# A change to a kernel

A Trainium2 kernel in raw Bass. Each change is traced through the code before it is run; then its result is given, and at the end why.

## The inputs

From the reference program:

~~~python
kernel_name = 'mk_adj_preln_d1_adj_r2_890202'
_drawn_inputs = setup_inputs
def setup_inputs(seed: int=0):
    np.random.seed(seed)
    _w = jnp.asarray
    def _rec_inputs():
        import jax
        import jax.numpy as jnp
        _gk = jax.random.key(seed)
        x = -0.0005207 + 1.001 * jax.random.normal(jax.random.fold_in(_gk, 1), (8192, 128), jnp.float32)
        _a = jax.random.bernoulli(jax.random.fold_in(_gk, 2), 0.000976562, (8192, 8192))
        _a = jnp.logical_or(_a, jnp.swapaxes(_a, -1, -2))
        _a = jnp.logical_or(_a, jnp.eye(8192, dtype=bool))
        _af = _a.astype(jnp.float32)
        _af = _af * jax.random.uniform(jax.random.fold_in(_gk, 3), (8192, 8192), jnp.float32, 0.05, 1)
        adj = _af
        return (x, adj)
    x, adj = _rec_inputs()
    def _L0_gnn_setup():
        import jax, jax.numpy as jnp
        import numpy as np
        N = 8192
        IN_DIM = 128
        OUT_DIM = 128
        def _message(X, A, W):
            deg = jnp.sum(A, axis=1, keepdims=True)
            A_norm = A / jnp.where(deg > 0, deg, 1.0)
            return A_norm @ X @ W
        key = jax.random.key(seed)
        k1, k2, k3, k4 = jax.random.split(key, 4)
        X = jax.random.normal(k1, (N, IN_DIM), dtype=jnp.float32)
        A = jax.random.uniform(k2, (N, N), dtype=jnp.float32)
        W_in = jax.random.normal(k3, (IN_DIM, OUT_DIM), dtype=jnp.float32) / np.sqrt(IN_DIM)
        W_out = jax.random.normal(k4, (IN_DIM, OUT_DIM), dtype=jnp.float32) / np.sqrt(IN_DIM)
        return {'X': X, 'A': A, 'W_in': W_in, 'W_out': W_out}
    _L0_gnn_all = _L0_gnn_setup()
    _L0_gnn_in = {k: v for k, v in _L0_gnn_all.items() if k in ('W_in', 'W_out')}
    del _L0_gnn_all
    return {'x': x, 'adj': adj, 'L0_gnn_W_in': _L0_gnn_in['W_in'], 'L0_gnn_W_out': _L0_gnn_in['W_out']}
def setup_inputs(seed=0):
    import zlib
    import numpy as np
    out = dict(_drawn_inputs(seed))
    spreads = {}
    factors = {}
    for name, (base, spread) in spreads.items():
        noise = np.random.default_rng([zlib.crc32(name.encode()), seed]).standard_normal(out[name].shape)
        drawn = base * np.exp(spread * noise) if base else spread * noise
        out[name] = jnp.asarray(drawn.astype(out[name].dtype))
    for name, factor in factors.items():
        out[name] = (out[name] * factor).astype(out[name].dtype)
    return out
~~~

## The kernel

This version passes the check below. Lines that stand in the diff are not repeated here, as marked.

~~~python
from contextlib import ExitStack
# ... lines 2 to 7 stand in the diff
    F32R = mybir.dt.float32r
    ALU = mybir.AluOpType
    ACT = mybir.ActivationFunctionType
    AX = mybir.AxisListType
    N, D = x.shape
    Q = 4
# ... lines 14 to 28 stand in the diff
            return ctx.enter_context(nc.sbuf_tensor(name, shape, dt))
        def pb(name):
# ... lines 31 to 37 stand in the diff
        w_in_sb = sb("w_in_sb", [P, D])
        w_out_sb = sb("w_out_sb", [P, D])
# ... lines 40 to 52 stand in the diff
        var_eps = sb("var_eps", [P, TILES])
        std = sb("std", [P, TILES])
        rstd = sb("rstd", [P, TILES])
        tmp = sb("tmp", [P, Q])
        tmp2 = sb("tmp2", [P, Q])
# ... lines 58 to 70 stand in the diff
        chunk_var = sem("chunk_var")
        chunk_std = sem("chunk_std")
        chunk_norm = sem("chunk_norm")
        chunk_hi = sem("chunk_hi")
# ... lines 75 to 82 stand in the diff
        col_used = sem("col_used")
        acc2_added = sem("acc2_added")
        out1_copied = sem("out1_copied")
        proj_ready = sem("proj_ready")
# ... lines 87 to 122 stand in the diff
            pool.wait_ge(ident_zeroed, 1)
# ... lines 124 to 268 stand in the diff
                dve.wait_ge(h_step, H_STEPS * c + 2 * Q)
                nc.vector.tensor_scalar(var_eps[:, tiles], mean_var[:, tiles, 1], LN_EPS, None,
                                        ALU.add).then_inc(chunk_var, 1)
            def chunk_normalise(c):
                tiles = slice(Q * c, Q * c + Q)
                dve.wait_ge(chunk_std, c + 1)
                steps = N_STEPS * c
                nc.vector.reciprocal(rstd[:, tiles], std[:, tiles]).then_inc(norm_step, 1)
                dve.wait_ge(norm_step, steps + 1)
                nc.vector.tensor_tensor(tmp[:, :], rstd[:, tiles], rstd[:, tiles], ALU.mult).then_inc(norm_step, 1)
                dve.wait_ge(norm_step, steps + 2)
                nc.vector.tensor_tensor(tmp2[:, :], tmp[:, :], var_eps[:, tiles], ALU.mult).then_inc(norm_step, 1)
                dve.wait_ge(norm_step, steps + 3)
                nc.vector.tensor_scalar(tmp[:, :], tmp2[:, :], -0.5, 1.5, ALU.mult, ALU.add).then_inc(norm_step, 1)
                dve.wait_ge(norm_step, steps + 4)
# ... lines 284 to 290 stand in the diff
                tiles = slice(Q * c, Q * c + Q)
                dve.wait_ge(chunk_hi, c + 1)
# ... lines 293 to 300 stand in the diff
                                        ALU.add).then_inc(acc2_added, 1)
            def guard(deg, step, count):
                nc.vector.tensor_scalar(tmp[:, :], deg, 0.0, None, ALU.max).then_inc(step, 1)
                dve.wait_ge(step, count + 1)
                nc.vector.scalar_tensor_tensor(tmp2[:, :], deg, 0.0, tmp[:, :], ALU.is_le, ALU.add).then_inc(step, 1)
                dve.wait_ge(step, count + 2)
                nc.vector.reciprocal(rdeg[:, :], tmp2[:, :]).then_inc(step, 1)
                dve.wait_ge(step, count + 3)
# ... lines 309 to 366 stand in the diff
            add_out2(LAST, BLOCKS - 1)
            finish_chunk(BLOCKS - 2, LAST + BLOCKS - 2)
            finish_rows(LAST, LAST + BLOCKS - 1)
            finish_chunk(BLOCKS - 1, LAST + BLOCKS)
def kernel(**inputs):
    import numpy as _np
    import concourse.bacc as _bacc
    from concourse import mybir as _mybir
    from concourse.bass_utils import run_bass_kernel_spmd as _run
    nc = _bacc.Bacc("TRN2", target_bir_lowering=False, num_devices=1)
    arrays, args = {}, []
    for name in ("x", "adj", "L0_gnn_W_in", "L0_gnn_W_out"):
        a = _np.ascontiguousarray(inputs[name])
        arrays[f"in_{name}"] = a
        args.append(nc.dram_tensor(f"in_{name}", a.shape, _mybir.dt.from_np(a.dtype), kind="ExternalInput").ap())
    shape = inputs["x"].shape
    args.append(nc.dram_tensor("out_0", shape, _mybir.dt.float32, kind="ExternalOutput").ap())
    gnn_layer_kernel(nc, *args)
    r = _run(nc, [arrays], core_ids=[0])
    return r.results[0]["out_0"]
~~~

## The check

Each version is built for the chip and then run in the instruction-level simulator with its race detector on. The run must end, and the outputs must be finite and agree with the reference within bounds. A version can fail by a data race, a semaphore race, a deadlock, NaN or inf, wrong values, a read of memory that it has not written, or a refusal by the build. The simulator fills memory that was never written with NaN and refuses most reads of bytes that still belong to an earlier tile. The race detector takes semaphore waits and drains, with what follows from them, as order. Queue order serves between TensorE's matmuls and transposes, except in the row-tile case below; on another engine it does not order a compute instruction's write after an earlier compute instruction's read, whatever the distance. It also counts as data races, when nothing orders them, two engines on one PSUM bank and 32-partition quadrant, reads included; two matmuls from different row tiles of one tiling mode into one bank and quadrant; and two Pool instructions in which different Q7 cores both read or both write the same 16 partitions, the cores being counted from each operand's start partition. A wait on an engine's compute instruction covers its earlier compute instructions. Most reads of SBUF or PSUM bytes last written under another tensor's name are refused, padding included.

## Change 1, to the kernel above

~~~diff
--- before.py
+++ after.py
@@ -2,6 +2,7 @@
 import concourse.bass as bass
 from concourse import mybir
 P = 128
+S = 32
 LN_EPS = 1e-5
 def gnn_layer_kernel(nc: bass.Bass, x: bass.AP, adj: bass.AP, w_in: bass.AP, w_out: bass.AP, out: bass.AP):
     F32 = mybir.dt.float32
@@ -14,15 +15,23 @@
     BW = Q * P
     PANELS = N // BW
     BLOCKS = N // BW
+    PAIRS = BLOCKS // 2
     TILES = N // P
-    UP = Q * BLOCKS
-    RAW = 4
+    UNITS = Q * BLOCKS
+    HALF = UNITS // 2
+    PAIR = 2 * Q
+    BUFS = 2
     RING = 4
     AHEAD = 2
-    assert D == P and PANELS == BLOCKS and BLOCKS % RAW == 0 and UP % RING == 0
-    x_tiles = x.rearrange("(t p) d -> p t d", p=P)
-    out_tiles = out.rearrange("(t p) d -> p t d", p=P)
-    adj_panels = adj.rearrange("(n q p) c -> n p q c", q=Q, p=P)
+    LAST = PANELS - 1
+    H_STEPS = 2 * Q
+    N_STEPS = 5
+    assert D == P and PANELS == BLOCKS and PAIRS % BUFS == 0 and UNITS % RING == 0
+    x_chunks = x.rearrange("(k p c) d -> k p (c d)", p=P, c=Q)
+    out_chunks = out.rearrange("(k p c) d -> k p (c d)", p=P, c=Q)
+    adj_panels = adj.rearrange("(n p c) j -> n p c j", p=P, c=Q)
+    adj_squares = adj.rearrange("(n i r) j -> n r i j", i=BW // S, r=S)
+    y_dram = nc.dram_tensor("y_rows", [PANELS, P, Q * D], F32, kind="Internal").ap()
     ctx = ExitStack()
     with ctx:
         def sb(name, shape, dt=F32):
@@ -31,7 +40,6 @@
             return ctx.enter_context(nc.psum_tensor(name, [P, BW], F32))
         def sem(name):
             return ctx.enter_context(nc.semaphore(name))
-        xy = sb("xy", [P, TILES, D])
         h_hi = sb("h_hi", [P, TILES, D], F32R)
         h_lo = sb("h_lo", [P, TILES, D], F32R)
         acc2 = sb("acc2", [P, N])
@@ -40,13 +48,18 @@
         ident = sb("ident", [P, P])
         colsum = sb("colsum", [P, TILES, PANELS])
         rowsum = sb("rowsum", [P, Q, BLOCKS])
-        raw = sb("raw", [P, RAW, Q, BW])
+        even = sb("even", [P, BUFS, Q, BW])
+        odd = sb("odd", [P, BUFS, Q, BW])
+        squares = sb("squares", [P, BUFS, BW // S, P])
+        col_t = sb("col_t", [P, 2, BW])
         row_hi = sb("row_hi", [P, RING, BW], F32R)
         row_lo = sb("row_lo", [P, RING, BW], F32R)
         col_hi = sb("col_hi", [P, RING, BW], F32R)
         col_lo = sb("col_lo", [P, RING, BW], F32R)
         hp_hi = sb("hp_hi", [P, Q, D], F32R)
         hp_lo = sb("hp_lo", [P, Q, D], F32R)
+        chunk = sb("chunk", [P, 2, Q, D])
+        rows = sb("rows", [P, Q, D])
         out1_sb = sb("out1_sb", [P, BW])
         stats = sb("stats", [P, Q, 6])
         mean_var = sb("mean_var", [P, TILES, 2])
@@ -58,13 +71,20 @@
         row_deg = sb("row_deg", [P, Q])
         col_deg = sb("col_deg", [P, Q])
         rdeg = sb("rdeg", [P, Q])
-        tr = [pb(f"tr{i}") for i in range(RING)]
+        norm = out1_sb[:, :].rearrange("p (q d) -> p q d", q=Q)
+        tr = [pb("tr0"), pb("tr1")]
         out2 = [pb("out2a"), pb("out2b")]
         out1 = pb("out1")
         proj = pb("proj")
-        x_loaded = [sem(f"x_loaded{c}") for c in range(BLOCKS)]
+        x_loaded = [sem("x_loaded0"), sem("x_loaded1")]
         w_loaded = sem("w_loaded")
-        raw_loaded = [sem(f"raw_loaded{r}") for r in range(RAW)]
+        even_loaded = [sem("even_loaded0"), sem("even_loaded1")]
+        odd_loaded = [sem("odd_loaded0"), sem("odd_loaded1")]
+        squares_loaded = [sem("squares_loaded0"), sem("squares_loaded1")]
+        rows_loaded = sem("rows_loaded")
+        y_stored = sem("y_stored")
+        y_loaded = [sem("y_loaded0"), sem("y_loaded1")]
+        out_stored = [sem("out_stored0"), sem("out_stored1")]
         ident_zeroed = sem("ident_zeroed")
         ident_ready = sem("ident_ready")
         acc2_zeroed = sem("acc2_zeroed")
@@ -75,8 +95,10 @@
         chunk_h = sem("chunk_h")
         hp_copied = sem("hp_copied")
         transposed = sem("transposed")
+        col_t_done = sem("col_t_done")
         row_hi_done = sem("row_hi_done")
-        row_lo_done = sem("row_lo_done")
+        row_lo_dve = sem("row_lo_dve")
+        row_lo_pool = sem("row_lo_pool")
         col_hi_done = sem("col_hi_done")
         col_lo_done = sem("col_lo_done")
         row_used = sem("row_used")
@@ -87,36 +109,55 @@
         proj_used = sem("proj_used")
         rowsum_read = sem("rowsum_read")
         h_step, norm_step, row_step, col_step = sem("h_step"), sem("norm_step"), sem("row_step"), sem("col_step")
-        out_stored = sem("out_stored")
-        norm = out1_sb[:, :].rearrange("p (q d) -> p q d", q=Q)
         block = ctx.enter_context(nc.Block())
         def wait(eng, semaphore, value):
             if not isinstance(value, int) or value > 0:
                 eng.wait_ge(semaphore, value)
-        LAST = PANELS - 1
-        H_STEPS = 2 * Q
-        N_STEPS = 5
+        def first_panel(p):
+            return isinstance(p, int) and p == 0
+        def on_pool(p, k):
+            return first_panel(p) or k % 2 == 1
+        def row_lo_count(p, k):
+            if first_panel(p):
+                return 0, k + 1
+            return HALF * (p + 1) + (k + 2) // 2, HALF * (p + 1) + (k + 1) // 2
+        def loads_of_slot(p, m):
+            return PAIRS // BUFS * p + m // BUFS + 1
+        def row_tile(k):
+            source = even if k % PAIR < Q else odd
+            return source[:, k // PAIR % BUFS, k % Q, :]
+        def col_tile(k):
+            return 2 * (k // PAIR) + k % 2, k % PAIR // 2
+        def tile_columns(cols, c):
+            return cols.rearrange("p (i c) -> p c i", c=Q)[:, c]
         @block.sync
         def _(sp):
-            def load_x(c):
-                sp.dma_start(xy[:, Q * c:Q * c + Q, :], x_tiles[:, Q * c:Q * c + Q, :]).then_inc(x_loaded[c], 16)
-            def load_blocks(p):
-                for b in range(BLOCKS):
-                    wait(sp, transposed, UP * p + Q * (b - RAW + 1))
-                    wait(sp, row_lo_done, UP * p + Q * (b - RAW + 1))
-                    if isinstance(p, int) and p == 0 and b + 2 < BLOCKS:
-                        load_x(b + 2)
-                    src = adj_panels[p] if isinstance(p, int) else adj_panels[bass.ds(p, 1)].rearrange("a p q c -> (a p) q c")
-                    sp.dma_start(raw[:, b % RAW], src[:, :, BW * b:BW * b + BW]).then_inc(raw_loaded[b % RAW], 16)
-            load_x(0)
-            load_x(1)
-            load_blocks(0)
+            def load_pairs(p):
+                for m in range(PAIRS):
+                    slot = m % BUFS
+                    transposes, even_rows, odd_rows = (
+                        count if isinstance(count, int) else sp.snap(count)
+                        for count in (HALF * p + Q * (m - BUFS + 1), row_lo_count(p, PAIR * (m - BUFS) + Q - 1)[1],
+                                      row_lo_count(p, PAIR * (m - BUFS) + PAIR - 1)[1]))
+                    col = 2 * m * BW
+                    if not first_panel(p):
+                        sp.wait_ge(row_lo_dve, even_rows)
+                    wait(sp, row_lo_pool, even_rows)
+                    wait(sp, transposed, transposes)
+                    sp.dma_start(even[:, slot], adj_panels[p][:, :, col:col + BW]).then_inc(even_loaded[slot], 16)
+                    wait(sp, col_t_done, transposes)
+                    for a in range(Q):
+                        quad = col + BW + P * a
+                        sp.dma_start(squares[S * a:S * a + S, slot], adj_squares[p][:, :, quad:quad + P]
+                                     ).then_inc(squares_loaded[slot], 16)
+                    if not first_panel(p):
+                        sp.wait_ge(row_lo_dve, odd_rows)
+                    wait(sp, row_lo_pool, odd_rows)
+                    sp.dma_start(odd[:, slot], adj_panels[p][:, :, col + BW:col + 2 * BW]
+                                 ).then_inc(odd_loaded[slot], 16)
+            load_pairs(0)
             with sp.Fori(1, PANELS) as p:
-                load_blocks(p)
-            for c in range(BLOCKS):
-                sp.wait_ge(proj_used, LAST + c + 1 if c < BLOCKS - 1 else PANELS + BLOCKS)
-                sp.dma_start(out_tiles[:, Q * c:Q * c + Q, :], xy[:, Q * c:Q * c + Q, :]).then_inc(out_stored, 16)
-            sp.wait_ge(out_stored, 16 * BLOCKS)
+                load_pairs(p)
         @block.gpsimd
         def _(pool):
             nc.gpsimd.memset(ident[:, :], 0.0).then_inc(ident_zeroed, 1)
@@ -124,145 +165,202 @@
             nc.gpsimd.affine_select(out=ident[:, :], in_=ident[:, :], compare_op=ALU.not_equal, fill=1.0, base=0,
                                     pattern=[[-1, P]], channel_multiplier=1).then_inc(ident_ready, 1)
             nc.gpsimd.memset(acc2[:, :], 0.0).then_inc(acc2_zeroed, 1)
-            def copy_panel_h(p):
-                for q in range(Q):
-                    wait(pool, row_used, UP * (p - 1) + UP - Q + q + 1)
-                    pool.wait_ge(chunk_h, p + 1)
-                    nc.gpsimd.tensor_copy(hp_hi[:, q:q + 1, :], h_hi[:, bass.ds(Q * p + q, 1), :]).then_inc(hp_copied, 1)
-                    nc.gpsimd.tensor_copy(hp_lo[:, q:q + 1, :], h_lo[:, bass.ds(Q * p + q, 1), :]).then_inc(hp_copied, 1)
-            copy_panel_h(0)
+            def split_units(p):
+                for k in range(UNITS):
+                    if on_pool(p, k):
+                        pool.wait_ge(row_hi_done, UNITS * p + k + 1)
+                        nc.gpsimd.tensor_tensor(row_lo[:, k % RING, :], row_tile(k),
+                                                row_hi[:, k % RING, :].bitcast(F32), ALU.subtract
+                                                ).then_inc(row_lo_pool, 1)
+            split_units(0)
             with pool.Fori(1, PANELS) as p:
-                copy_panel_h(p)
+                split_units(p)
         @block.tensor
         def _(pe):
-            def transpose(q, b, t):
-                return nc.tensor.transpose(tr[q % RING][:, P * t:P * t + P], raw[:, b % RAW, t, P * q:P * q + P],
+            def transpose(k, t):
+                source = even[:, k // PAIR % BUFS, t, :]
+                return nc.tensor.transpose(tr[k // 2 % 2][:, P * t:P * t + P], tile_columns(source, col_tile(k)[1]),
                                            ident[:, :])
-            def wait_transpose(p, b, q):
-                wait(pe, col_lo_done, UP * p + Q * b + q - RING + 1)
-                if q == 0:
-                    pe.wait_ge(raw_loaded[b % RAW], 16 * (BLOCKS // RAW * p + b // RAW + 1))
-            def project(rhs, lhs):
-                for q in range(Q):
-                    last = nc.tensor.matmul(proj[:, P * q:P * q + P], lhs[:, P * q:P * q + P], rhs[:, :],
-                                            start=True, stop=True)
-                last.then_inc(proj_ready, 1)
+            def wait_transpose(p, k):
+                wait(pe, col_lo_done, UNITS * p + k - 3)
+                if k % PAIR == 0:
+                    pe.wait_ge(even_loaded[k // PAIR % BUFS], 16 * loads_of_slot(p, k // PAIR))
             def project_panel(p, used):
                 pe.wait_ge(out1_copied, p + 1)
                 wait(pe, proj_used, used)
-                project(w_in_sb, out1_sb)
+                for q in range(Q):
+                    last = nc.tensor.matmul(proj[:, P * q:P * q + P], out1_sb[:, P * q:P * q + P], w_in_sb[:, :],
+                                            start=True, stop=True)
+                last.then_inc(proj_ready, 1)
             def project_chunk(c, used):
                 pe.wait_ge(acc2_added, BLOCKS * LAST + c + 1)
                 pe.wait_ge(proj_used, used)
-                project(w_out_sb, acc2[:, BW * c:BW * c + BW])
-            def multiply_blocks(p, first=False, last=False):
-                for b in range(BLOCKS):
-                    if not first and b == 1:
+                for q in range(Q):
+                    last = nc.tensor.matmul(proj[:, P * q:P * q + P], tile_columns(acc2[:, BW * c:BW * c + BW], q),
+                                            w_out_sb[:, :], start=True, stop=True)
+                last.then_inc(proj_ready, 1)
+            def multiply_units(p, last=False):
+                first = first_panel(p)
+                for k in range(UNITS):
+                    unit = UNITS * p + k
+                    b, q, slot = k // Q, k % Q, k % RING
+                    if k == Q and not first:
                         project_panel(p - 1, p - 1)
-                    if last and b >= 2:
-                        project_chunk(b - 2, PANELS - 1 + b - 2)
-                    for q in range(Q):
-                        unit = UP * p + Q * b + q
-                        ahead = Q * b + q + AHEAD
-                        transposes = not last or ahead < UP
-                        if transposes:
-                            ap, ab, aq = (p, ahead // Q, ahead % Q) if ahead < UP else (p + 1, 0, ahead - UP)
-                            wait_transpose(ap, ab, aq)
-                            transpose(aq, ab, 0)
-                        pe.wait_ge(row_lo_done, unit + 1)
-                        if b == 0:
-                            pe.wait_ge(hp_copied, 2 * (Q * p + q + 1))
-                        if q == 0:
-                            wait(pe, acc2_added, BLOCKS * p + b - 1)
-                        slot = q % RING
-                        o2 = out2[b % 2][:, :]
-                        nc.tensor.matmul(o2, hp_hi[:, q, :], row_hi[:, slot, :], start=q == 0, stop=False)
-                        if transposes:
-                            transpose(aq, ab, 1)
-                        nc.tensor.matmul(o2, hp_hi[:, q, :], row_lo[:, slot, :], start=False, stop=False)
-                        if transposes:
-                            transpose(aq, ab, 2)
-                        nc.tensor.matmul(o2, hp_lo[:, q, :], row_hi[:, slot, :], start=False,
-                                         stop=q == Q - 1).then_inc(row_used, 1)
-                        if transposes:
-                            transpose(aq, ab, 3).then_inc(transposed, 1)
-                        pe.wait_ge(col_lo_done, unit + 1)
-                        if b == 0 and q == 0:
-                            wait(pe, out1_copied, p)
-                        if first and q == 0:
-                            pe.wait_ge(chunk_h, b + 1)
-                        t = Q * b + q
-                        o1 = out1[:, :]
-                        nc.tensor.matmul(o1, h_hi[:, t, :], col_hi[:, slot, :], start=t == 0, stop=False)
-                        nc.tensor.matmul(o1, h_hi[:, t, :], col_lo[:, slot, :], start=False, stop=False)
-                        nc.tensor.matmul(o1, h_lo[:, t, :], col_hi[:, slot, :], start=False,
-                                         stop=t == TILES - 1).then_inc(col_used, 1)
+                    if q == 0 and last and b >= 2:
+                        project_chunk(b - 2, LAST + b - 2)
+                    ahead = k + AHEAD
+                    transposes = k % 2 == 0 and not (last and ahead >= UNITS)
+                    if transposes:
+                        wait_transpose(*((p, ahead) if ahead < UNITS else (p + 1, ahead - UNITS)))
+                        transpose(ahead % UNITS, 0)
+                    if on_pool(p, k):
+                        pe.wait_ge(row_lo_pool, row_lo_count(p, k)[1])
+                    else:
+                        pe.wait_ge(row_lo_dve, row_lo_count(p, k)[0])
+                    if b == 0:
+                        pe.wait_ge(hp_copied, 2 * (Q * p + q + 1))
+                    if q == 0:
+                        wait(pe, acc2_added, BLOCKS * p + b - 1)
+                    o2 = out2[b % 2][:, :]
+                    nc.tensor.matmul(o2, hp_hi[:, q, :], row_hi[:, slot, :], start=q == 0, stop=False)
+                    if transposes:
+                        transpose(ahead % UNITS, 1)
+                    nc.tensor.matmul(o2, hp_hi[:, q, :], row_lo[:, slot, :], start=False, stop=False)
+                    if transposes:
+                        transpose(ahead % UNITS, 2)
+                    nc.tensor.matmul(o2, hp_lo[:, q, :], row_hi[:, slot, :], start=False,
+                                     stop=q == Q - 1).then_inc(row_used, 1)
+                    if transposes:
+                        transpose(ahead % UNITS, 3).then_inc(transposed, 1)
+                    pe.wait_ge(col_lo_done, unit + 1)
+                    if k == 0:
+                        wait(pe, out1_copied, p)
+                    c, tile = col_tile(k)
+                    t = Q * c + tile
+                    if first:
+                        pe.wait_ge(chunk_h, c + 1)
+                    o1 = out1[:, :]
+                    nc.tensor.matmul(o1, h_hi[:, t, :], col_hi[:, slot, :], start=k == 0, stop=False)
+                    nc.tensor.matmul(o1, h_hi[:, t, :], col_lo[:, slot, :], start=False, stop=False)
+                    nc.tensor.matmul(o1, h_lo[:, t, :], col_hi[:, slot, :], start=False,
+                                     stop=k == UNITS - 1).then_inc(col_used, 1)
             pe.wait_ge(ident_ready, 1)
             pe.wait_ge(w_loaded, 32)
-            for q in range(AHEAD):
-                wait_transpose(0, 0, q)
-                for t in range(Q - 1):
-                    transpose(q, 0, t)
-                transpose(q, 0, Q - 1).then_inc(transposed, 1)
-            multiply_blocks(0, first=True)
+            wait_transpose(0, 0)
+            for t in range(Q - 1):
+                transpose(0, t)
+            transpose(0, Q - 1).then_inc(transposed, 1)
+            multiply_units(0)
             with pe.Fori(1, LAST) as p:
-                multiply_blocks(p)
-            multiply_blocks(LAST, last=True)
-            project_chunk(BLOCKS - 2, PANELS - 1 + BLOCKS - 2)
-            project_panel(LAST, PANELS - 1 + BLOCKS - 1)
-            project_chunk(BLOCKS - 1, PANELS + BLOCKS - 1)
+                multiply_units(p)
+            multiply_units(LAST, last=True)
+            project_chunk(BLOCKS - 2, LAST + BLOCKS - 2)
+            project_panel(LAST, LAST + BLOCKS - 1)
+            project_chunk(BLOCKS - 1, LAST + BLOCKS)
         @block.scalar
         def _(act):
-            act.dma_start(w_in_sb[:, :], w_in).then_inc(w_loaded, 16)
-            act.dma_start(w_out_sb[:, :], w_out).then_inc(w_loaded, 16)
+            def flat(tiles):
+                return tiles.rearrange("p q d -> p (q d)")
+            def load_x(c):
+                wait(act, chunk_norm, c - 1)
+                act.dma_start(flat(chunk[:, c % 2]), x_chunks[c]).then_inc(x_loaded[c % 2], 16)
+            def load_rows(p):
+                wait(act, y_stored, 16 * p)
+                act.dma_start(flat(rows[:, :, :]), x_chunks[p]).then_inc(rows_loaded, 16)
+            def store_y(p):
+                act.wait_ge(proj_used, p + 1)
+                act.dma_start(y_dram[p], flat(rows[:, :, :])).then_inc(y_stored, 16)
+            def load_y(c):
+                wait(act, out_stored[c % 2], 16 * (c // 2))
+                act.dma_start(flat(chunk[:, c % 2]), y_dram[c]).then_inc(y_loaded[c % 2], 16)
+            def store_out(c):
+                act.wait_ge(proj_used, LAST + c + 1 if c < BLOCKS - 1 else PANELS + BLOCKS)
+                done = chunk[:, c % 2] if c < BLOCKS - 1 else rows[:, :, :]
+                act.dma_start(out_chunks[c], flat(done)).then_inc(out_stored[c % 2], 16)
             def chunk_sqrt(c):
+                tiles = slice(Q * c, Q * c + Q)
                 act.wait_ge(chunk_var, c + 1)
-                tiles = slice(Q * c, Q * c + Q)
                 nc.scalar.activation(std[:, tiles], var_eps[:, tiles], ACT.Sqrt).then_inc(chunk_std, 1)
             def chunk_relu(c):
                 act.wait_ge(chunk_norm, c + 1)
                 nc.scalar.activation(h_hi[:, Q * c:Q * c + Q, :], norm, ACT.Relu).then_inc(chunk_hi, 1)
-            def split_units(p, first=False):
-                for b in range(BLOCKS):
-                    for q in range(Q):
-                        unit = UP * p + Q * b + q
-                        slot = q % RING
-                        if q == 0:
-                            act.wait_ge(raw_loaded[b % RAW], 16 * (BLOCKS // RAW * p + b // RAW + 1))
-                        if b == 0 and q == 0:
-                            wait(act, rowsum_read, p)
-                        wait(act, row_used, unit - RING + 1)
-                        nc.scalar.activation(row_hi[:, slot, :], raw[:, b % RAW, q, :], ACT.Copy,
-                                             accum_out=rowsum[:, q, b:b + 1]).then_inc(row_hi_done, 1)
-                        act.wait_ge(transposed, unit + 1)
-                        wait(act, col_used, unit - RING + 1)
-                        t = Q * b + q
-                        nc.scalar.activation(col_hi[:, slot, :], tr[slot][:, :], ACT.Copy,
-                                             accum_out=colsum[:, t, bass.ds(p, 1)]).then_inc(col_hi_done, 1)
-                        if first and q == 1 and b + 2 < BLOCKS:
-                            chunk_sqrt(b + 2)
-                        if first and q == 2 and b + 1 < BLOCKS:
-                            chunk_relu(b + 1)
-                        if not first and b == 0 and q == 1:
-                            copy_out1(p - 1)
             def copy_out1(p):
-                act.wait_ge(col_used, UP * p + UP)
+                act.wait_ge(col_used, UNITS * p + UNITS)
                 wait(act, proj_ready, p)
                 nc.scalar.activation(out1_sb[:, :], out1[:, :], ACT.Copy).then_inc(out1_copied, 1)
-            chunk_sqrt(0)
-            chunk_relu(0)
-            chunk_sqrt(1)
-            split_units(0, first=True)
-            with act.Fori(1, PANELS) as p:
+            def split_units(p, last=False):
+                first = first_panel(p)
+                for k in range(UNITS):
+                    unit = UNITS * p + k
+                    b, q, slot, m = k // Q, k % Q, k % RING, k // PAIR
+                    if q == 0:
+                        loaded = (even_loaded, odd_loaded)[b % 2][m % BUFS]
+                        act.wait_ge(loaded, 16 * loads_of_slot(p, m))
+                    if k == 0:
+                        wait(act, rowsum_read, p)
+                    wait(act, row_used, unit - RING + 1)
+                    nc.scalar.activation(row_hi[:, slot, :], row_tile(k), ACT.Copy,
+                                         accum_out=rowsum[:, q, b:b + 1]).then_inc(row_hi_done, 1)
+                    if k % 2 == 0:
+                        act.wait_ge(transposed, HALF * p + k // 2 + 1)
+                        source = tr[k // 2 % 2][:, :]
+                    else:
+                        act.wait_ge(col_t_done, HALF * p + k // 2 + 1)
+                        source = col_t[:, k // 2 % 2, :]
+                    wait(act, col_used, unit - RING + 1)
+                    c, tile = col_tile(k)
+                    nc.scalar.activation(col_hi[:, slot, :], source, ACT.Copy,
+                                         accum_out=colsum[:, Q * c + tile, bass.ds(p, 1)]).then_inc(col_hi_done, 1)
+                    if first:
+                        if q == 0 and b + 2 < BLOCKS:
+                            if b + 4 < BLOCKS:
+                                load_x(b + 4)
+                        if q == 2 and b + 2 < BLOCKS:
+                            chunk_relu(b + 2)
+                        if q == 3 and b + 3 < BLOCKS:
+                            chunk_sqrt(b + 3)
+                    else:
+                        if k == 1:
+                            copy_out1(p - 1)
+                        if b == 3 and q == 0:
+                            store_y(p - 1)
+                        if b == 5 and q == 0:
+                            load_rows(p)
+                    if last:
+                        if b == 0 and q == 2:
+                            load_y(0)
+                            load_y(1)
+                        if b >= 3 and q == 1:
+                            store_out(b - 3)
+                        if b >= 3 and q == 3:
+                            load_y(b - 1)
+            load_x(0)
+            load_x(1)
+            act.dma_start(w_in_sb[:, :], w_in).then_inc(w_loaded, 16)
+            act.dma_start(w_out_sb[:, :], w_out).then_inc(w_loaded, 16)
+            load_rows(0)
+            for c in range(2):
+                chunk_sqrt(c)
+                chunk_relu(c)
+                load_x(c + 2)
+            chunk_sqrt(2)
+            split_units(0)
+            with act.Fori(1, LAST) as p:
                 split_units(p)
+            split_units(LAST, last=True)
             copy_out1(LAST)
+            for c in range(BLOCKS - 3, BLOCKS):
+                store_out(c)
+            act.wait_ge(out_stored[0], 16 * BLOCKS // 2)
+            act.wait_ge(out_stored[1], 16 * BLOCKS // 2)
+            act.wait_ge(y_stored, 16 * LAST)
         @block.vector
         def _(dve):
             def chunk_stats(c):
                 tiles = slice(Q * c, Q * c + Q)
-                dve.wait_ge(x_loaded[c], 16)
-                for q in range(Q):
-                    nc.vector.bn_stats(stats[:, q, :], xy[:, Q * c + q, :]).then_inc(h_step, 1)
+                dve.wait_ge(x_loaded[c % 2], 16 * (c // 2 + 1))
+                for q in range(Q):
+                    nc.vector.bn_stats(stats[:, q, :], chunk[:, c % 2, q, :]).then_inc(h_step, 1)
                 dve.wait_ge(h_step, H_STEPS * c + Q)
                 for q in range(Q):
                     nc.vector.bn_aggr(mean_var[:, Q * c + q, :], stats[:, q, :]).then_inc(h_step, 1)
@@ -284,7 +382,7 @@
                 nc.vector.tensor_tensor(tmp2[:, :], rstd[:, tiles], tmp[:, :], ALU.mult).then_inc(norm_step, 1)
                 dve.wait_ge(norm_step, steps + 5)
                 for q in range(Q):
-                    last = nc.vector.tensor_scalar(norm[:, q, :], xy[:, Q * c + q, :], mean_var[:, Q * c + q, 0:1],
+                    last = nc.vector.tensor_scalar(norm[:, q, :], chunk[:, c % 2, q, :], mean_var[:, Q * c + q, 0:1],
                                                    tmp2[:, q:q + 1], ALU.subtract, ALU.mult)
                 last.then_inc(chunk_norm, 1)
             def chunk_low(c):
@@ -293,8 +391,8 @@
                 nc.vector.scalar_tensor_tensor(h_lo[:, tiles, :], norm, 0.0, h_hi[:, tiles, :].bitcast(F32),
                                                ALU.max, ALU.subtract).then_inc(chunk_h, 1)
             def add_out2(p, b):
-                dve.wait_ge(row_used, UP * p + Q * b + Q)
-                if b == 0 and isinstance(p, int) and p == 0:
+                dve.wait_ge(row_used, UNITS * p + Q * b + Q)
+                if b == 0 and first_panel(p):
                     dve.wait_ge(acc2_zeroed, 1)
                 cols = slice(BW * b, BW * b + BW)
                 nc.vector.tensor_tensor(acc2[:, cols], out2[b % 2][:, :], acc2[:, cols],
@@ -309,58 +407,83 @@
             def sum_rows():
                 nc.vector.tensor_reduce(row_deg[:, :], rowsum[:, :, :], AX.X, ALU.add).then_inc(rowsum_read, 1)
             def finish_rows(p, uses):
+                dve.wait_ge(rows_loaded, 16 * (p + 1))
                 dve.wait_ge(rowsum_read, p + 1)
                 guard(row_deg[:, :], row_step, 3 * p)
                 dve.wait_ge(proj_ready, uses + 1)
                 for q in range(Q):
-                    tile = xy[:, bass.ds(Q * p + q, 1), :]
-                    part = proj[:, P * q:P * q + P].rearrange("p (a d) -> p a d", a=1)
-                    last = nc.vector.scalar_tensor_tensor(tile, part, rdeg[:, q:q + 1], tile, ALU.mult, ALU.add)
+                    last = nc.vector.scalar_tensor_tensor(rows[:, q, :], proj[:, P * q:P * q + P], rdeg[:, q:q + 1],
+                                                          rows[:, q, :], ALU.mult, ALU.add)
                 last.then_inc(proj_used, 1)
             def finish_chunk(c, uses):
-                dve.wait_ge(col_hi_done, UP * LAST + Q * c + Q)
+                dve.wait_ge(col_hi_done, UNITS * LAST + PAIR * (c // 2 + 1))
                 nc.vector.tensor_reduce(col_deg[:, :], colsum[:, Q * c:Q * c + Q, :], AX.X, ALU.add).then_inc(col_step, 1)
                 dve.wait_ge(col_step, 4 * c + 1)
                 guard(col_deg[:, :], col_step, 4 * c + 1)
                 dve.wait_ge(proj_ready, uses + 1)
-                dve.wait_ge(proj_used, uses)
-                for q in range(Q):
-                    tile = xy[:, Q * c + q, :]
+                if c < BLOCKS - 1:
+                    dve.wait_ge(y_loaded[c % 2], 16 * (c // 2 + 1))
+                else:
+                    dve.wait_ge(proj_used, uses)
+                for q in range(Q):
+                    tile = chunk[:, c % 2, q, :] if c < BLOCKS - 1 else rows[:, q, :]
                     last = nc.vector.scalar_tensor_tensor(tile, proj[:, P * q:P * q + P], rdeg[:, q:q + 1], tile,
                                                           ALU.mult, ALU.add)
                 last.then_inc(proj_used, 1)
-            def split_units(p, first=False, last=False):
-                for b in range(BLOCKS):
-                    for q in range(Q):
-                        unit = UP * p + Q * b + q
-                        slot = q % RING
+            def copy_h(p, q):
+                wait(dve, row_used, UNITS * p - Q + q + 1)
+                dve.wait_ge(chunk_h, p + 1)
+                nc.vector.tensor_copy(hp_hi[:, q:q + 1, :], h_hi[:, bass.ds(Q * p + q, 1), :]).then_inc(hp_copied, 1)
+                nc.vector.tensor_copy(hp_lo[:, q:q + 1, :], h_lo[:, bass.ds(Q * p + q, 1), :]).then_inc(hp_copied, 1)
+            def transpose_odd(p, k):
+                slot = k // PAIR % BUFS
+                if k % PAIR == 1:
+                    dve.wait_ge(squares_loaded[slot], 16 * Q * loads_of_slot(p, k // PAIR))
+                tile = squares[:, slot].rearrange("p i (s c) -> p c i s", c=Q)[:, col_tile(k)[1]]
+                nc.vector.transpose(col_t[:, k // 2 % 2, :].rearrange("p (t m) -> p m t", t=Q),
+                                    tile).then_inc(col_t_done, 1)
+            def split_units(p, last=False):
+                first = first_panel(p)
+                for k in range(UNITS):
+                    unit = UNITS * p + k
+                    b, q, slot = k // Q, k % Q, k % RING
+                    if k % 2 == 0:
+                        wait(dve, col_hi_done, unit - 2)
+                        wait(dve, col_lo_done, unit - 2)
+                        transpose_odd(p, k + 1)
+                    if b == 0:
+                        copy_h(p, q)
+                    if not on_pool(p, k):
                         dve.wait_ge(row_hi_done, unit + 1)
-                        nc.vector.tensor_tensor(row_lo[:, slot, :], raw[:, b % RAW, q, :],
-                                                row_hi[:, slot, :].bitcast(F32), ALU.subtract).then_inc(row_lo_done, 1)
-                        dve.wait_ge(col_hi_done, unit + 1)
-                        nc.vector.tensor_tensor(col_lo[:, slot, :], tr[slot][:, :],
-                                                col_hi[:, slot, :].bitcast(F32), ALU.subtract).then_inc(col_lo_done, 1)
-                        if q == 1 and b > 0:
-                            add_out2(p, b - 1)
-                        if q == 1 and b == 0 and not first:
-                            add_out2(p - 1, BLOCKS - 1)
-                        if first:
-                            if q == 0 and b + 2 < BLOCKS:
-                                chunk_stats(b + 2)
-                            if q == 1 and b + 1 < BLOCKS:
-                                chunk_normalise(b + 1)
-                            if q == 3 and b + 1 < BLOCKS:
-                                chunk_low(b + 1)
-                        elif b == 1 and q == 3:
-                            finish_rows(p - 1, p - 1)
-                        if last and b >= 2 and q == 3:
-                            finish_chunk(b - 2, LAST + b - 2)
+                        nc.vector.tensor_tensor(row_lo[:, slot, :], row_tile(k), row_hi[:, slot, :].bitcast(F32),
+                                                ALU.subtract).then_inc(row_lo_dve, 1)
+                    dve.wait_ge(col_hi_done, unit + 1)
+                    source = tr[k // 2 % 2][:, :] if k % 2 == 0 else col_t[:, k // 2 % 2, :]
+                    nc.vector.tensor_tensor(col_lo[:, slot, :], source, col_hi[:, slot, :].bitcast(F32),
+                                            ALU.subtract).then_inc(col_lo_done, 1)
+                    if q == 1 and b > 0:
+                        add_out2(p, b - 1)
+                    if k == 1 and not first:
+                        add_out2(p - 1, BLOCKS - 1)
+                    if first:
+                        if q == 1 and b + 2 < BLOCKS:
+                            chunk_normalise(b + 2)
+                        if q == 2 and b + 3 < BLOCKS:
+                            chunk_stats(b + 3)
+                        if q == 3 and b + 2 < BLOCKS:
+                            chunk_low(b + 2)
+                    elif b == 1 and q == 3:
+                        finish_rows(p - 1, p - 1)
+                    if last and b >= 2 and q == 3:
+                        finish_chunk(b - 2, LAST + b - 2)
                 sum_rows()
-            chunk_stats(0)
-            chunk_normalise(0)
-            chunk_low(0)
-            chunk_stats(1)
-            split_units(0, first=True)
+            dve.sem_inc(row_lo_dve, 2 * HALF)
+            for c in range(2):
+                chunk_stats(c)
+                chunk_normalise(c)
+                chunk_low(c)
+            chunk_stats(2)
+            split_units(0)
             with dve.Fori(1, LAST) as p:
                 split_units(p)
             split_units(LAST, last=True)
~~~

### Trace

1. Hunks in order.
   - Constants: `S = 32`, PAIRS=8, UNITS=64, HALF=32, PAIR=8, BUFS=2, LAST=15. Rows are regrouped as 4p+c, and an internal `y_dram` is added.
   - SBUF: `xy` and `raw` go; `even`, `odd`, `squares`, `col_t`, `chunk` and `rows` come.
   - PSUM and semaphores: `tr` shrinks to two banks. `x_loaded` drops to two semaphores, `row_lo_done` splits in two, and load and store semaphores are added.
   - Helpers: `row_lo_count`, `row_tile`, `col_tile`, `tile_columns`.
   - SP: paired loads. Pool: takes over `row_lo` subtractions. PE: transposes even units only.
   - ACT: takes the x, rows, y and output DMAs. DVE: 32×32 transposes for odd units, plus a moved chunk schedule.

2. Space in bytes per partition.
   - `h_hi`, `h_lo`, `acc2`: 98304. Weights and `ident`: 1536. `colsum`, `rowsum`: 4352.
   - `even`, `odd`, `squares`: 49152. `col_t`: 4096. Four rings: 32768. `hp_*`: 4096.
   - `chunk`: 4096. `rows`, `out1_sb`: 4096. Small tiles: about 1460.
   - The total is near 203950, against about 212992 usable. PSUM uses six banks of eight. Both fit.

3. Does the regrouped layout still line up? An even transpose puts column node 4i+c on partition i and row 4p+t at free position 128t+p. `x_chunks` puts node 512k+4p+c on partition p, so `h_hi[:, t, :]` matches. For odd blocks, `squares` partition 32a+r, index (i, j) holds row 32i+r, column 128a+j. After a 32×32 block transpose, partition 32a+s holds column 4(32a+s)+c, with rows streaming as 32i+r. The output view `"p (t m) -> p m t"` sends row 4m+t to 128t+m. The layouts agree. Whether the builder accepts differing 3-D shapes on the two sides of `nc.vector.transpose` is not shown; the streamed element counts are equal at 512.

4. `row_lo` counts. Panel 0 is all Pool, giving 64. `dve.sem_inc(row_lo_dve, 2 * HALF)` gives DVE the same 64. In panel 1, unit 0 (DVE) expects 32·2+1=65 and unit 1 (Pool) expects 64+1=65. Both are right. For p=1, m=0, `even_rows` is 64−6=58. Slot 0 last held units 48 to 55, whose even half ends at Pool count 52, so 58 is stricter yet still reachable from panel 0. The reuse is covered.

5. `tr` and `col_t` reuse. Transpose of unit k waits `col_lo_done` for k−3, which covers the occupant k−4 of the same bank. `transpose_odd(p, k + 1)` waits both `col_hi_done` and `col_lo_done` for unit−2, which covers odd unit k−3. `squares_loaded` is awaited at the full 64 per load. These close.

6. `chunk` preload in panel 0. `load_x(c)` does `wait(act, chunk_norm, c - 1)`, so loading chunk c waits for normalisation of chunk c−2, the occupant of slot c%2. Before the unit loop ACT runs `load_x(0)` and `load_x(1)` with no wait. For c=0,1 it then runs sqrt, relu and `load_x(c + 2)`, with waits of 1 and 2. DVE runs stats, normalise and low for chunks 0 and 1, then `chunk_stats(2)`. At loop entry `chunk_norm` is 2, chunks 2 and 3 are being loaded, and ACT also does `chunk_sqrt(2)`. None of this blocks. Reuse of `norm` is ordered, since the `norm_step` waits of the next chunk cover the earlier `chunk_low`.

7. Can ACT pass the first x load inside the loop? At b=0, q=0 (k=0), after `col_hi` of unit 0, ACT meets `if q == 0 and b + 2 < BLOCKS`, then `load_x(b + 4)`, which is `load_x(4)`. Its wait is `chunk_norm >= 3`. ACT's stream is in order, so nothing later on ACT runs before that.

8. Who supplies the third `chunk_norm`? Only `chunk_normalise` increments it, once per chunk. Chunks 0 and 1 are done, so chunk 2 is needed. On DVE that call sits under `if q == 1 and b + 2 < BLOCKS: chunk_normalise(b + 2)`, in trip k=1. DVE's trips run as follows.
   - k=0: `transpose_odd(0, 1)`, `copy_h(0, 0)`, wait `col_hi_done >= 1`, then `col_lo`. The waits of the `first` branch need q of 1, 2 or 3, so nothing is normalised here.
   - k=1: `copy_h(0, 1)`, then `dve.wait_ge(col_hi_done, unit + 1)`, which is 2, then `col_lo`, and only then `chunk_normalise(2)`.

9. Who supplies `col_hi_done` = 2? Only ACT's `col_hi` activation for k=1, which follows `load_x(4)` in ACT's stream.
   - ACT waits for `chunk_norm` 3, which DVE gives after `col_hi_done` 2.
   - DVE waits for `col_hi_done` 2, which ACT gives after `chunk_norm` 3.

   Could another increment break the cycle? Step 8 shows `chunk_norm` has one source, and `col_hi_done` is incremented only in ACT's unit loop. Could the DMA wait be detached from the ACT stream? The Trainium skill, in the DMA page, says DMA engines do not wait on semaphores: the wait is made on the issuing sequencer before dispatch. So the wait holds the ACT queue and the cycle is real.

10. Does an earlier failure come first? Up to k=0 each engine has its inputs.
    - `even`, `squares` and `odd` for pairs 0 and 1 load without waits.
    - `ident` is ready, and Pool's subtractions follow `row_hi_done`.
    - PE's unit 0 waits are met: `hp_copied` by `copy_h`, `chunk_h` 1 by the prologue.
    - `stats` and `mean_var` are written before use.

    PE then stops at unit 1 on `col_lo_done`, and SP stops behind the loads of later pairs.

11. The remaining places.
    - `chunk_relu(b + 2)` at q=2 follows the normalise at q=1, and `chunk_sqrt(b + 3)` at q=3 follows the stats at q=2. Those orders agree; only the load at q=0 sits one unit before its producer.
    - The tail's `load_y(b - 1)` and `store_out(b - 3)` wait on work of DVE from the block before, so no similar cycle shows there.
    - Register indexing such as `adj_panels[p]` depends on the builder, which is not shown.

12. Forecast: ACT and DVE block each other in the first panel between units 0 and 1, on every schedule, since neither wait has another source. A refusal over transpose shapes or register indexing is only possible, while the cycle is certain once the kernel builds. The run should end as a deadlock.

Verdict before the run: it deadlocks (chance of passing: 3 in 100).

### Result

The version deadlocked.

~~~text
DeadlockException: Deadlock detected!
simulate(): machine quiescent with 29 timeline(s) still parked — deadlock:
  core 0 I-3293: parked on SemWait { wait: SyncWait { sync_type: semaphore, id: 120, ant_name: Some("chunk_norm"), wait_mode: sem_ge_imm, wait_value: Some(3), wait_reg: None }, receive_overhead_ns: 4 }
  core 0 I-448: parked on SemWait { wait: SyncWait { sync_type: semaphore, id: 126, ant_name: Some("row_hi_done"), wait_mode: sem_ge_imm, wait_value: Some(2), wait_reg: None }, receive_overhead_ns: 35 }
  core 0 I-5147: parked on SemWait { wait: SyncWait { sync_type: semaphore, id: 129, ant_name: Some("col_hi_done"), wait_mode: sem_ge_imm, wait_value: Some(2), wait_reg: None }, receive_overhead_ns: 7 }
[cut]
~~~

## Trying a fix

Steps 7 to 9 already hold the fault. The `chunk_norm` wait for 3 is that of `load_x(4)` on ACT, and the `col_hi_done` wait for 2 is DVE's in trip k=1. The `row_hi_done` wait for 2 is Pool's for unit 1. The load must follow a unit whose `col_hi` releases the normalisation.

~~~diff
--- before.py
+++ after.py
@@ -313,9 +313,8 @@
                                          accum_out=colsum[:, Q * c + tile, bass.ds(p, 1)]).then_inc(col_hi_done, 1)
                     if first:
-                        if q == 0 and b + 2 < BLOCKS:
+                        if q == 2 and b + 2 < BLOCKS:
+                            chunk_relu(b + 2)
                             if b + 4 < BLOCKS:
                                 load_x(b + 4)
-                        if q == 2 and b + 2 < BLOCKS:
-                            chunk_relu(b + 2)
                         if q == 3 and b + 3 < BLOCKS:
                             chunk_sqrt(b + 3)
~~~

At q=2 ACT has already issued the `col_hi` of q=1, and `chunk_relu(b + 2)` waits for the same `chunk_norm` count as `load_x(b + 4)`, so the load adds no blocking. The chunk arrives for `chunk_stats(b + 4)` in the next block, and its slot was released by the normalisation. No count or space changes. Later panels and their waits on the counts seeded by `sem_inc` have not run yet, the layout of `nc.vector.transpose` has not been compared with the reference, and a fault there could still show. Chance of passing: 85 in 100.

The patched version passed the check.

The pass confirms the forecast: the patch cures the fault, and the later panels, the seeded counts and the transpose layout hold in the simulator; the version was not run on a chip. The load keeps its place on ACT and its two slots, and gives up only the earlier issue point. That point could not have worked while the normalisation stands at `q == 1`. No other printed place needs mending.

## Why change 1 failed

The deciding rule comes from the code: a wait in an in-order stream cannot be met by work that needs a later instruction of that stream, and neither semaphore here has another source. Before the change SP loaded each x chunk into its own part of `xy`, with no wait on `chunk_norm`. The Trainium skill's DMA page puts a DMA's wait on the issuing sequencer, so a chip would hang too (not run).

The trace in hindsight. The forecast was right, and steps 7 to 9 decided it.

Step 10 is false in "PE then stops at unit 1 on `col_lo_done`": at `k` = 1 PE first meets `pe.wait_ge(row_lo_pool, row_lo_count(p, k)[1])`, asking for 2. Pool has given 1, because its second subtraction waits for ACT's next `row_hi`.

Step 11 is loose on the tail: `load_y` waits directly on `out_stored`, raised by ACT's own store DMAs, and that wait depends on DVE's `proj_used` through `store_out`. Its finding of no cycle there holds, as the patched version ran to its end.

The build doubts of steps 3, 11 and 12 are settled, since the program reached the simulator, and the layouts that step 3 derived agree with the values of the passing run.

To carry over. When a buffer reload with a wait is placed in one engine's in-order unit loop, find the unit in which the other engine gives the awaited count, and check that neither this unit nor anything ahead of it in that engine's stream needs something the first engine issues after the wait.
